# A change to a kernel

A Trainium2 kernel in raw Bass. Each change is traced through the code before it is run; then its result is given, and at the end why.

## The inputs

From the reference program:

~~~python
kernel_name = 'mk_gnn_ffn_d1_gnn_r16_3cc95a'
~~~

The reference program's inputs, by name, type and shape:

~~~text
x: float32 [625, 768]
src: int32 [10000]
dst: int32 [10000]
L0_gnn_W1: float32 [768, 768]
L0_gnn_b1: float32 [768]
L0_gnn_W2: float32 [768, 768]
L0_gnn_b2: float32 [768]
L0_ffn_ln1_g: float32 [768]
L0_ffn_ln1_b: float32 [768]
L0_ffn_ln2_g: float32 [768]
L0_ffn_ln2_b: float32 [768]
L0_ffn_Wq: float32 [12, 768, 64]
L0_ffn_Wk: float32 [12, 768, 64]
L0_ffn_Wv: float32 [12, 768, 64]
L0_ffn_Wp: float32 [768, 768]
L0_ffn_bp: float32 [768]
L0_ffn_Wg: float32 [768, 8]
L0_ffn_W1: float32 [8, 768, 3072]
L0_ffn_b1: float32 [8, 3072]
L0_ffn_W2: float32 [8, 3072, 768]
L0_ffn_b2: float32 [8, 768]
~~~

## The kernel

This version passes the check below. Parts that the changes do not touch are left out, as marked.

~~~python
from contextlib import ExitStack
import concourse.bass as bass
from concourse import mybir
F32 = mybir.dt.float32
F32R = mybir.dt.float32r
BF16 = mybir.dt.bfloat16
F16 = mybir.dt.float16
I32 = mybir.dt.int32
U32 = mybir.dt.uint32
ALU = mybir.AluOpType
ACT = mybir.ActivationFunctionType
AX = mybir.AxisListType.X
N, D = 625, 768
NE = 10000
H, HS = 12, 64
E, DF = 8, 3072
EPS = 1e-5
P = 125
C = N // P
HALF = 314
NP = 2 * HALF
DC = D // 128
HB = D // 2
# ... lines 24 to 30 left out
CAP = 128
K_OVER = N // CAP
TILES = E + K_OVER
CH = 3 * D
FCH = DF // (CH // DC)
FW = CH // DC
JW = FW // 128
SCH = 2 * FCH
# ... lines 39 to 45 stand in the diff
RAWS = 4
GNN1, GNN2, WV, WP = range(4)
FRONT = 8
F_SLOTS, F_RAWS = 3, 2
F_SLOT = (0, 1, 2, 0, 1, 2, 0, 1)
# ... lines 51 to 54 left out
PLACE_COL = (0, D, 0, D, 2 * D, 2 * D)
# ... lines 56 to 64 left out
E_SLOT = 2
# ... lines 66 to 70 left out
P1_BANK = (6, 0, 2, 6, 4)
PR = P + 2
ONE_COL = N + 1
DEG_BANK = 5
EARLY_X = 3
# ... lines 76 to 83 stand in the diff
def build(nc, x, src, dst, gW1, gb1, gW2, gb2, ln1_g, ln1_b, ln2_g, ln2_b,
          Wq, Wk, Wv, Wp, bp, Wg, W1, b1, W2, b2, out):
    ctx = ExitStack()
    with ctx:
        def sb(name, shape, dt, stack=ctx):
            return stack.enter_context(nc.sbuf_tensor(name, shape, dt))
        def sem(name):
            return ctx.enter_context(nc.semaphore(name))
# ... lines 92 to 99 left out
        x1_d = nc.dram_tensor("x1_d", (N, D), F32, kind="Internal").ap()
        xf_d = nc.dram_tensor("xf_d", (N, D), F32, kind="Internal").ap()
        hs_d = nc.dram_tensor("hs_d", ((TILES + 1) * CAP, D), F32, kind="Internal").ap()
        ys_d = nc.dram_tensor("ys_d", ((TILES + 1) * CAP, D), F32, kind="Internal").ap()
        ident = sb("ident", [128, 128], F32)
        cmask = sb("cmask", [P, (C - 1) * P + 126], F32)
        before = sb("before", [P, P], BF16)
# ... lines 107 to 111 left out
        lnT = sb("lnT", [128, 4 * DC], F32)
        rows = sb("rows", [4 * DC, 128], F32)
        b1T = sb("b1T", [128, E * DF // 128], F32)
# ... lines 115 to 119 left out
        bc = [sb(f"bc{i}", [128, D], F32) for i in range(2)]
# ... lines 121 to 139 left out
        wtok = sb("wtok", [P, C], F32)
        eidx = sb("eidx", [P, C], I32)
# ... lines 142 to 145 left out
        raw = [sb(f"raw{i}", [128, CH], F32) for i in range(F_RAWS)]
        whi = [sb(f"whi{i}", [128, CH], F32R) for i in range(F_SLOTS - 1)]
        wlo = [sb(f"wlo{i}", [128, CH], F32R) for i in range(F_SLOTS - 1)]
        RW = region("rw", 2 * CH,
                    [("h0", [P, C, D], F32)],
                    [("whi2", [128, CH], F32R), ("wlo2", [128, CH], F32R)],
                    [("k0h", [128, NP], F32R), ("k0l", [128, NP], F32R), ("kgap", [128, 2 * CH - 4 * NP - 16], F32),
                     ("k1h", [128, NP], F32R), ("k1l", [128, NP], F32R)],
                    [("xfb", [P, C, D], F32)])
        h0, xfb = RW["h0"], RW["xfb"]
        whi.append(RW["whi2"])
        wlo.append(RW["wlo2"])
        RB = 7680
        R0 = region("r0", RB,
                    [("xTh", [128, DC, NP], F32R), ("xTl", [128, DC, NP], F32R)],
                    [("h1h", [P, C, D], F32R), ("h1l", [P, C, D], F32R)],
                    [("xf", [P, C, D], F32), ("n1", [P, C, D], F32)],
                    [("qh", [128, PAIRS, NP], F32R), ("ql", [128, PAIRS, NP], F32R)],
                    [("whi3", [128, CH], F32R), ("wlo3", [128, CH], F32R),
                     ("hs", [128, D], F32), ("hgf", [128, DC, CAP], F32),
                     ("hgh", [128, DC, CAP], F32R), ("hgl", [128, DC, CAP], F32R)])
        R1 = region("r1", RB,
                    [("S", [PR, C, NP], I32), ("ohs", [P, EU, NP], BF16), ("ohd", [P, EU, HALF], BF16)],
                    [("h0h", [P, C, D], F32R), ("h0l", [P, C, D], F32R)],
                    [("agh", [128, DC, NP], F32R), ("agl", [128, DC, NP], F32R)],
                    [("hTh", [128, DC, NP], F32R), ("hTl", [128, DC, NP], F32R)],
                    [("raw2", [128, CH], F32), ("raw3", [128, CH], F32),
                     ("hid", [128, 2, FW], F32), ("bia", [128, 2, JW, CAP], F32), ("ysb", [128, D], F32),
                     ("tp", [P, E, E], F32), ("oh0", [P, C, CAP], F32)])
        R2 = region("r2", RB + 608,
# ... lines 176 to 179 left out
                    [("pr", [P, PRS, NP - 2], F32), ("pTh", [P, 2, C, 2 * P], F32R), ("pTl", [P, 2, C, 2 * P], F32R)],
                    [("x2", [P, C, D], F32), ("base", [P, C, D], F32),
                     ("rt", [P, 10, 48], F32), ("iotac", [P, CAP], F32)])
        R3 = region("r3", RB,
                    [("xs", [P, C, D], F32), ("tmp", [P, 2, D], F32),
# ... lines 185 to 192 stand in the diff
        whi += [R0["whi3"]]
        wlo += [R0["wlo3"]]
        whi, wlo = ([t[(n + E_SLOT) % SLOTS] for n in range(SLOTS)] for t in (whi, wlo))
        S, ohs, ohd = R1["S"], R1["ohs"], R1["ohd"]
# ... lines 197 to 205 left out
        hs, hgf, hg = R0["hs"], R0["hgf"], (R0["hgh"], R0["hgl"])
# ... lines 207 to 210 left out
        k_ = [(RW["k0h"], RW["k0l"]), (RW["k1h"], RW["k1l"])]
        x2, base = R2["x2"], R2["base"]
        xs, tmp, b1r = R3["xs"], R3["tmp"], R3["b1r"]
        aff = (R2["aff0"], R2["aff1"])
# ... lines 215 to 224 stand in the diff
        def wide(b, rows_):
            return ps[0:rows_, b:b + 2, 0:HB]
        def halves(t):
            return t.rearrange("p (a b) -> p a b", a=2)
        def blocks(b, rows_, n, width=128):
            flat = ps[0:rows_, b:b + 2, :].rearrange("p a b -> p (a b)")
            return flat[:, 0:n * 128].rearrange("p (n w) -> p n w", w=128)[:, :, 0:width]
        def turned_part(u):
            nb = min(u // 2 % C + 1, 4)
            return ps[0:P, 4 + (u // (2 * C) + u) % 2, 0:512].rearrange("p (n w) -> p n w", w=128)[:, 0:nb, 0:P]
        def pT_part(t, u):
            return t[:, u // 2 % 2, 0:min(u // 2 % C + 1, 4), P * (u % 2):P * (u % 2 + 1)]
        def last_turned(m):
            return ps[0:P, 4 + m % 2, 0:256].rearrange("p (n w) -> p n w", w=128)[:, :, 0:P]
        def pT_last(t, m):
            return t[:, (C * m + 4) % 2, 4, :].rearrange("p (n w) -> p n w", w=P)
        def score_bank(u):
            c, r = u // 2 % C, u % 2
            return 2 * r if c == 4 else 2 * (c % 2) + r
        def score_rows(u):
            b = score_bank(u)
            if u // 2 % C < 4:
                return ps[0:P, b, :]
# ... lines 248 to 264 left out
        def place(p, tensors):
            return [t[:, PLACE_COL[p]:PLACE_COL[p] + D] for t in tensors[PLACE_SLOT[p]]]
        def raw_unit(j):
            return raw[j % RAW_PLACES // 3][:, j % 3 * D:(j % 3 + 1) * D]
# ... lines 269 to 285 left out
        s_raw = [sem(f"raw_in{i}") for i in range(RAWS)]
# ... lines 287 to 308 left out
        s_tr, s_trh, s_trl, s_pv, s_pvh, s_pvl = (sem(n) for n in (
            "probs_turned", "probs_hi", "probs_lo", "heads_done", "heads_hi", "heads_lo"))
        s_wp, s_x2, s_base, s_n2, s_x2T, s_h2T, s_gate = (sem(n) for n in (
            "attn_projected", "x2_made", "base_made", "n2_made", "x2_turned", "h2T_made", "gates_done"))
# ... lines 313 to 324 stand in the diff
        s_ohe, s_ohT, s_ohl, s_yhalf, s_yh, s_yl, s_sel, s_yin = (sem(n) for n in (
            "last_expert_marked", "marks_turned", "marks_ready", "last_y_half", "last_y_hi", "last_y_lo", "last_y_spread",
            "other_y_added"))
        s_yev, s_yst, s_zt, s_fin, s_out = (sem(n) for n in ("y_read", "y_stored", "zeros_made", "out_made", "out_stored"))
# ... lines 329 to 368 left out
        FULL = [raw_value(FRONT - 2), raw_value(FRONT - 1), 0, 0]
        block = ctx.enter_context(nc.Block())
        @block.sync
        def _(sp):
# ... lines 373 to 378 left out
            def front(n):
                m, half = divmod(n, 2)
                r = raw[n % F_RAWS]
                if m == WV:
                    for c in range(3):
                        sp.dma_start(wview(r)[:, c, :].rearrange("p (h s) -> p h s", h=H),
                                     head(mats[m])[3 * half + c]).then_inc(s_raw[n % F_RAWS], 16)
                else:
                    sp.dma_start(wview(r), mat(mats[m])[:, 3 * half:3 * half + 3, :]
                                 ).then_inc(s_raw[n % F_RAWS], 16)
# ... lines 389 to 404 left out
            def weights(e, t):
                for n in range(SCH):
                    if not isinstance(t, int) or n >= RAWS:
                        sp.wait_ge(s_mlo, SCH * t + n + 1 - RAWS)
# ... lines 409 to 413 left out
                    if n < FCH:
                        sp.dma_start(r[:, :].rearrange("p (c f) -> p c f", c=DC),
                                     W1v[e, :, :, n * FW:(n + 1) * FW]).then_inc(s_raw[n % RAWS], 16)
                    else:
                        sp.dma_start(wview(r), W2v[e, :, JW * (n - FCH):JW * (n - FCH + 1), :]
                                     ).then_inc(s_raw[n % RAWS], 16)
# ... lines 420 to 424 left out
            for c in range(C):
                sp.wait_ge(s_fin, FIN_ORDER.index((c, 1)) + 1)
                r0, r1 = PARTS[0]
                sp.dma_start(tok(out)[r0:r1, c, :], base[r0:r1, c, :]).then_inc(s_out, 16)
            with sp.If(n_over > 0):
# ... lines 430 to 433 left out
                for c in range(C):
                    sp.wait_ge(s_fin2, c + 1)
                    for r0, r1 in PARTS:
                        sp.dma_start(tok(out)[r0:r1, c, :], base[r0:r1, c, :]).then_inc(s_out2, 16)
# ... lines 438 to 440 left out
        def _(g):
            step = Count(g, s_pool)
            gp = nc.gpsimd
            gp.iota(iota16[:, :], pattern=[[1, 626]], base=0, channel_multiplier=0,
                    allow_small_or_imprecise_dtypes=True).then_inc(s_iota, 1)
            step(gp.memset(ident[:, :], 0.0))
            gp.affine_select(out=ident[:, :], in_=ident[:, :], compare_op=ALU.not_equal, fill=1.0,
                             base=0, pattern=[[-1, 128]], channel_multiplier=1).then_inc(s_const, 1)
            gp.memset(onesb[:, :], 1.0).then_inc(s_const, 1)
            step(gp.memset(cmask[:, :], 0.0))
            gp.affine_select(out=cmask[:, (C - 1) * P:], in_=cmask[:, (C - 1) * P:], compare_op=ALU.is_ge, fill=-1e30,
                             base=0, pattern=[[-1, 126]], channel_multiplier=1).then_inc(s_const, 1)
            step(gp.memset(before[:, :], 1.0))
            gp.affine_select(out=before[:, :], in_=before[:, :], compare_op=ALU.is_gt, fill=0.0,
                             base=0, pattern=[[1, P]], channel_multiplier=-1).then_inc(s_const, 1)
            gp.iota(shift8[:, :], pattern=[[-CAP, E]], base=CAP * (E - 1), channel_multiplier=0,
                    allow_small_or_imprecise_dtypes=True).then_inc(s_const, 1)
            step(gp.memset(tri8[:, :, :], float(CAP)))
            gp.affine_select(out=tri8[:, :, :], in_=tri8[:, :, :], compare_op=ALU.is_gt, fill=0.0,
                             base=0, pattern=[[1, E], [-1, E]], channel_multiplier=0).then_inc(s_const, 1)
            gp.iota(iota8[:, :], pattern=[[1, E]], base=0, channel_multiplier=0,
                    allow_small_or_imprecise_dtypes=True).then_inc(s_const, 1)
            gp.iota(capk[:, :], pattern=[[CAP, K_OVER]], base=CAP, channel_multiplier=0,
                    allow_small_or_imprecise_dtypes=True).then_inc(s_const, 1)
            g.wait_ge(s_x, 32)
            for i, a in enumerate((gb1, gb2)):
                g.dma_start(bc[i][:, :], row(a).broadcast_to((128, D))).then_inc(s_bc, 16)
            g.wait_ge(s_bc, 32)
            g.wait_ge(s_xb, C)
            g.dma_start(bc[1][:, :], row(bp).broadcast_to((128, D))).then_inc(s_bp, 16)
            g.wait_ge(s_bp, 16)
            for c in range(C):
                g.wait_ge(s_n1, c + 1)
                gp.tensor_tensor(xf[:, c, :], xf[:, c, :], bc[1][0:P, :], ALU.add).then_inc(s_xfb, 1)
# ... lines 475 to 481 stand in the diff
            for t in range(TILES + 1):
                g.dma_start(hs_d[t * CAP:(t + 1) * CAP, :], bc[0][0:CAP, :]).then_inc(s_zero, 16)
            for t in range(E, TILES + 1):
                g.dma_start(ys_d[t * CAP:(t + 1) * CAP, :], bc[0][0:CAP, :]).then_inc(s_zero, 16)
            g.dma_start(ys_d[0:CAP, :], bc[0][0:CAP, :]).then_inc(s_yst, 16)
# ... lines 487 to 492 left out
            gp.iota(iotac[:, :], pattern=[[1, CAP]], base=0, channel_multiplier=0,
# ... lines 494 to 496 left out
            for r0, r1 in PARTS:
                g.dma_start(base[r0:r1, :, :], tok(x1_d)[r0:r1, :, :]).then_inc(s_x1ld, 16)
            g.wait_ge(s_x1ld, 32)
            for c in range(C):
                g.wait_ge(s_x2, c + 1)
                gp.tensor_tensor(base[:, c, :], base[:, c, :], x2[:, c, :], ALU.add).then_inc(s_base, 1)
# ... lines 503 to 505 left out
            for c in range(C):
                g.indirect_dma_start(out=hs_d[:, :], out_offset=bass.IndirectOffsetOnAxis(ap=slot[:, c:c + 1], axis=0),
                                     in_=n2[:, c, :], in_offset=None).then_inc(s_scat, 16)
            def next_in(t):
                g.wait_ge(s_hgT, t + 1)
                g.dma_start(hs[0:CAP, :], hs_d[bass.ds((t + 1) * CAP, CAP), :]).then_inc(s_hs, 16)
            def y_out(t):
                g.wait_ge(s_yev, 2 * t)
                g.dma_start(ys_d[bass.ds(t * CAP, CAP), :], ysb[0:CAP, :]).then_inc(s_yst, 16)
            def y_back(c, at):
                g.indirect_dma_start(out=x2[:, c, :], out_offset=None, in_=ys_d[:, :],
                                     in_offset=bass.IndirectOffsetOnAxis(ap=at[:, c:c + 1], axis=0)
# ... lines 518 to 527 stand in the diff
            for c in range(C):
                y_back(c, slot1)
            for c in range(C):
                g.wait_ge(s_yg[c], 16)
            n_over = g.value_load(over[0:1, 0:1], min_val=0, max_val=K_OVER)
# ... lines 533 to 544 left out
        def _(a):
            act = nc.scalar
            def hi(out_, in_, s, func=ACT.Copy):
                act.activation(out_, in_, func).then_inc(s, 1)
# ... lines 549 to 553 left out
            def front(n):
                if n >= F_SLOTS:
                    a.wait_ge(*slot_free(n))
                a.wait_ge(s_raw[n % F_RAWS], raw_value(n))
                hi(front_w[F_SLOT[n]][0][:, :], raw[n % F_RAWS][:, :], s_fhi)
            for i, w in enumerate((ln1_g, ln1_b, ln2_g, ln2_b)):
# ... lines 560 to 565 left out
            for c in range(C):
                act.activation(h0[:, c, :], xs[:, c, :], ACT.Identity, accum_out=lsum[:, c:c + 1]).then_inc(s_lsum, 1)
            def centred(c):
                if c >= 2:
                    a.wait_ge(s_xtr, 2 * c - 2)
                act.activation(tmp[:, c % 2, :], xs[:, c, :], ACT.Identity, bias=nmean[:, c:c + 1]).then_inc(s_xc, 1)
# ... lines 572 to 574 left out
            def counts(g):
                a.wait_ge(s_ohused, BOUNDS[g + 1])
                act.activation(cint[g][:, :, :], ps[0:PR, 0:C, 0:HALF], ACT.Copy).then_inc(s_cint, 1)
            def h0_out(c):
                a.wait_ge(s_p1, c + 1)
                act.activation(halves(h0[:, c, :]), wide(P1_BANK[c], P), ACT.Copy).then_inc(s_hev, 1)
# ... lines 581 to 602 left out
            act.activation(lnT[:, :], ps[:, 4, 0:4 * DC], ACT.Copy).then_inc(s_miscev, 1)
            act.activation(b1T[:, :], ps[:, 4, 128:320], ACT.Copy).then_inc(s_miscev, 1)
            a.wait_ge(s_S, 2)
            for c in range(C):
                act.activation(Sd[0][:, c, :], S[:, c, :], ACT.Copy).then_inc(s_Shi, 1)
# ... lines 608 to 611 left out
            for c in range(C):
# ... lines 613 to 615 left out
                act.activation(h0p[0][:, c, :], h0[:, c, :], ACT.Identity, scale=rx[:, 1, c:c + 1]).then_inc(s_h0h, 1)
# ... lines 617 to 625 left out
            def h_turned(c):
# ... lines 627 to 629 left out
                for m in range(DC):
                    act.activation(aff[c % 2][:, m, :], blocks(2 * (c % 2), 128, DC, P)[:, m, :], ACT.Identity,
                                   scale=lnT[:, m:m + 1], bias=lnT[:, DC + m:DC + m + 1]).then_inc(s_aff, 1)
# ... lines 633 to 677 left out
            def wp_hi(k):
# ... lines 679 to 681 left out
                a.wait_ge(s_raw[n], raw_value(2 * WP + n))
                hi(place(p, front_w)[0], raw[n][:, PLACE_COL[p]:PLACE_COL[p] + D], s_fhi)
            def split_hi(n, t):
                if isinstance(t, int) and n < SLOTS:
                    a.wait_ge(*USED[WP])
                else:
                    a.wait_ge(s_used, SCH * t + n + 1 - SLOTS)
                a.wait_ge(s_raw[n % RAWS], (SCH // RAWS * 16) * t + FULL[n % RAWS] + 16 * (n // RAWS + 1))
                hi(whi[n % SLOTS][:, :], raw[n % RAWS][:, :], s_mhi)
            def exponent(u):
                n = score_cols(u)
                a.wait_ge(s_mx, u + 1)
                act.activation(pr[:, u % PRS, 0:n], pr[:, u % PRS, 0:n], ACT.Exp, bias=negmax[:, u % 4, :],
                               scale=-1.0, accum_out=ssum[:, u // 2 % 2, u % 2:u % 2 + 1]).then_inc(s_ex, 1)
            def normed(u):
                n = (u // 2 % C + 1) * P
                a.wait_ge(s_rs, u // 2 + 1)
                act.activation(pr[:, u % PRS, 0:n], pr[:, u % PRS, 0:n], ACT.Copy,
                               scale=rsum[:, u // 2 % 2, u % 2:u % 2 + 1]).then_inc(s_nm[1], 1)
            def turned(u):
# ... lines 702 to 704 left out
                hi(pT_part(pT[0], u), turned_part(u), s_trh)
            def heads_out(t):
                a.wait_ge(s_pv, t + 1)
                for u in (2 * t, 2 * t + 1):
                    hi(heads_home(q[0], u), heads_part(u), s_pvh)
            for i in range(STEPS + 3):
# ... lines 711 to 721 left out
                if 1 <= i <= STEPS and i % C == 0:
                    a.wait_ge(s_tr5, i // C)
                    hi(pT_last(pT[0], i // C - 1), last_turned(i // C - 1), s_trh5)
# ... lines 725 to 732 left out
            def h2_turned(c):
                a.wait_ge(s_x2T, c + 1)
                for m0, m1 in ((0, 4), (4, DC)):
                    act.activation(h2T[:, m0:m1, c * P:(c + 1) * P], blocks(0, 128, DC, P)[:, m0:m1, :], ACT.Copy
                                   ).then_inc(s_h2T, 1)
            for c in range(C):
                if c:
                    h2_turned(c - 1)
# ... lines 741 to 747 stand in the diff
            split_hi(2, 0)
            def tile_part(n_in, part):
                a.wait_ge(s_hgT, n_in)
                for m in part:
                    act.activation(hgf[:, m, :], blocks(6, 128, DC, CAP)[:, m, :], ACT.Identity,
                                   scale=lnT[:, 2 * DC + m:2 * DC + m + 1],
                                   bias=lnT[:, 3 * DC + m:3 * DC + m + 1]).then_inc(s_hga, 1)
# ... lines 755 to 768 stand in the diff
            def y_read(t):
                a.wait_ge(s_used, SCH * t)
                a.wait_ge(s_yst, 16 * t)
                act.activation(ysb[0:CAP, 0:HB], ps[0:CAP, 4, 0:HB], ACT.Copy).then_inc(s_yev, 1)
            def tile(t, first=False):
                for k in range(SCH):
                    if k == 0 and not first:
                        for n in range(AHEAD):
                            split_hi(n, t)
                        y_read(t)
                    if k + AHEAD < SCH and not (first and k == 0):
                        split_hi(k + AHEAD, t)
                    if 1 <= k <= FCH:
                        a.wait_ge(s_used, SCH * t + k)
                        if k >= 3:
                            a.wait_ge(s_hidT, FCH * t + k - 2)
                        act.activation(hid[0:CAP, (k - 1) % 2, :], ps[0:CAP, (k - 1) % 2, 0:FW], ACT.Copy
                                       ).then_inc(s_hidev, 1)
                    if 2 <= k <= FCH + 1:
                        a.wait_ge(s_bia, FCH * t + k - 1)
                        if first and k - 2 == OVER_N2:
                            a.wait_ge(s_scat, 16 * C)
# ... lines 791 to 797 stand in the diff
                    if k == max(TILE_STEPS):
                        tile_hi(DC * t + 2 * DC - EARLY)
# ... lines 800 to 808 stand in the diff
            for c in range(C):
                a.wait_ge(s_fin, FIN_ORDER.index((c, 1)) + 1)
                r0, r1 = PARTS[1]
                a.dma_start(tok(out)[r0:r1, c, :], base[r0:r1, c, :]).then_inc(s_out, 16)
# ... lines 813 to 820 left out
        def _(d):
            dve = nc.vector
            step = Count(d, s_vec)
            def lo(out_, in_, hi_, s, relu=False):
                if relu:
                    dve.scalar_tensor_tensor(out_, in_, 0.0, hi_, ALU.max, ALU.subtract).then_inc(s, 1)
                else:
                    dve.tensor_tensor(out_, in_, hi_, ALU.subtract).then_inc(s, 1)
            def front(n):
                d.wait_ge(s_fhi, n + 1)
                w_hi, w_lo = front_w[F_SLOT[n]]
                lo(w_lo[:, :], raw[n % F_RAWS][:, :], w_hi[:, :], s_flo)
            def front_quarter(i):
# ... lines 834 to 836 left out
                cols = slice(k * CH // 4, (k + 1) * CH // 4)
                ins = dve.tensor_tensor(w_lo[:, cols], raw[n][:, cols], w_hi[:, cols], ALU.subtract)
                if k == 3:
                    ins.then_inc(s_flo, 1)
            def rsqrt(in_, by, op, out_, n, per=None):
# ... lines 842 to 844 left out
                else:
                    dve.tensor_scalar(var[:, 0:n], in_, per, by, ALU.mult, op).then_inc(s_var, 1)
                d.wait_ge(s_root, rsqrts[0])
                step(dve.reciprocal(root[:, 0:n], root[:, 0:n]))
                step(dve.scalar_tensor_tensor(newt[:, 0:n], root[:, 0:n], -0.5, root[:, 0:n], ALU.mult, ALU.mult))
# ... lines 850 to 865 left out
            def onehots(i):
# ... lines 867 to 870 left out
                dve.tensor_scalar(ohd[:, j, :], iota16[:, 0:HALF], ef[:, 3, i:i + 1], ef[:, 2, i:i + 1],
                                  ALU.is_equal, ALU.mult).then_inc(s_oh, 1)
# ... lines 873 to 879 left out
            for i in range(EC):
                onehots(i)
                if i == MEANS_AT:
                    d.wait_ge(s_lsum, C)
                    dve.tensor_scalar(nmean[:, :], lsum[:, :], -1.0 / D, None, ALU.mult).then_inc(s_nmean, 1)
# ... lines 885 to 898 left out
            dve.tensor_copy(last_row[:, :], ident[0:PR, PR - 1:PR + 1]).then_inc(s_ones, 1)
# ... lines 900 to 906 left out
            def x_plus_b2(c):
                dve.tensor_tensor(xs[:, c, :], xs[:, c, :], bc[1][0:P, :], ALU.add).then_inc(s_xb, 1)
# ... lines 909 to 920 left out
            dve.tensor_tensor(rx[:, 1, :], rx[:, 0, :], dinv[:, :], ALU.mult).then_inc(s_dinv, 1)
            d.wait_ge(s_dinv, 1)
            for c in range(C):
# ... lines 924 to 929 left out
                dve.scalar_tensor_tensor(h0p[1][:, c, :], h0[:, c, :], rx[:, 1, c:c + 1], h0p[0][:, c, :],
                                         ALU.mult, ALU.subtract).then_inc(s_h0l, 1)
# ... lines 932 to 934 left out
            for c in range(C):
# ... lines 936 to 938 left out
                dve.scalar_tensor_tensor(tmp[:, c % 2, :].rearrange("p (a b) -> p a b", a=2), wide(2 * (c % 4), P),
                                         dinv[:, c:c + 1], bc[0][0:P, :].rearrange("p (a b) -> p a b", a=2),
                                         ALU.mult, ALU.add).then_inc(s_tb, 1)
# ... lines 942 to 963 left out
            for i in range(C + 1):
                if i < C:
                    d.wait_ge(s_xw, i + 1)
                    dve.scalar_tensor_tensor(xs[:, i, :].rearrange("p (a b) -> p a b", a=2), wide(4 + 2 * (i % 2), P),
                                             dinv[:, i:i + 1], xs[:, i, :].rearrange("p (a b) -> p a b", a=2),
                                             ALU.mult, ALU.add).then_inc(s_x1, 1)
# ... lines 970 to 1030 left out
            def maximum(u):
# ... lines 1032 to 1037 left out
                dve.tensor_tensor_reduce(pr[:, u % PRS, 0:n], score_rows(u)[:, 0:n],
                                         cmask[:, (C - 1 - c) * P:(C - 1 - c) * P + n], -(float(D) ** -0.5), 1e38,
                                         ALU.add, ALU.min, negmax[:, u % 4, :]).then_inc(s_mx, 1)
            def normed(u):
                n = (u // 2 % C + 1) * P
                dve.tensor_scalar(pr[:, u % PRS, 0:n], pr[:, u % PRS, 0:n], rsum[:, u // 2 % 2, u % 2:u % 2 + 1], None,
                                  ALU.mult).then_inc(s_nm[0], 1)
# ... lines 1045 to 1053 left out
            for i in range(STEPS + 3):
# ... lines 1055 to 1070 left out
                if 1 <= i <= STEPS:
# ... lines 1072 to 1074 left out
                    if i % C == 0:
                        d.wait_ge(s_trh5, i // C)
                        lo(pT_last(pT[1], i // C - 1), last_turned(i // C - 1), pT_last(pT[0], i // C - 1), s_trl5)
# ... lines 1078 to 1086 left out
            def split_lo(n, t):
                d.wait_ge(s_mhi, SCH * t + n + 1)
                lo(wlo[n % SLOTS][:, :], raw[n % RAWS][:, :], whi[n % SLOTS][:, :], s_mlo)
            d.wait_ge(s_xfld, 64)
            for c in range(C):
                d.wait_ge(s_wp, c + 1)
                dve.tensor_tensor(x2[:, c, :].rearrange("p (a b) -> p a b", a=2), wide(WP_BANK[c], P),
                                  xfb[:, c, :].rearrange("p (a b) -> p a b", a=2), ALU.add).then_inc(s_x2, 1)
                d.wait_ge(s_x2, c + 1)
                norm(c, n2[:, c, :], x2[:, c, :]).then_inc(s_n2, 1)
            across = lambda v_: v_.rearrange("p (o e) -> p o e", o=1).broadcast_to((P, C, E))
            down = lambda v_: v_.rearrange("p (c o) -> p c o", o=1).broadcast_to((P, C, E))
# ... lines 1099 to 1104 stand in the diff
            ix8 = rt[:, 2, 0:C * E].rearrange("p (c e) -> p c e", e=E).bitcast(U32)
            ohe = rt[:, 3, 0:C * E].rearrange("p (c e) -> p c e", e=E)
            ef5 = rt[:, 6, 8:8 + C]
            step(dve.tensor_tensor(lg, ps[0:P, 2, 0:C * E].rearrange("p (c e) -> p c e", e=E), shift_, ALU.subtract))
            step(dve.tensor_tensor(lg, lg, down(rstd2[:, :]), ALU.mult))
            step(dve.tensor_tensor(lg, lg, across(gbias[:, 0:E]), ALU.add))
# ... lines 1111 to 1116 left out
            dve.tensor_tensor(rt[:, 6, 0:C], mx8[:, :, 0], mx8[:, :, 0], ALU.subtract)
            dve.tensor_copy(eidx[:, :], ix8[:, :, 0])
            step(dve.tensor_copy(ef5, ix8[:, :, 0]))
            ohb = rt[:, 4, 0:C * E // 2].bitcast(BF16).rearrange("p (c e) -> p c e", e=E)
            for to in (ohb, ohe):
                last = dve.tensor_tensor(to, iota8[:, :].rearrange("p (o e) -> p o e", o=1).broadcast_to((P, C, E)),
                                         ef5.rearrange("p (c o) -> p c o", o=1).broadcast_to((P, C, E)), ALU.is_equal)
                last.then_inc(s_oh8, 1)
            d.wait_ge(s_oh8, 2)
# ... lines 1126 to 1132 stand in the diff
            nov = rt[:, 5, 0:E]
            ovend = rt[:, 5, 8:8 + E]
            ovb = rt[:, 5, 16:16 + E]
            rank = rt[:, 5, 24:24 + C]
            own = rt[:, 5, 32:32 + C]
            far = rt[:, 5, 40:40 + C]
            kk = rt[:, 6, 16:16 + C]
            away = rt[:, 6, 24:24 + C]
            home = rt[:, 9, 0:C]
            tk = rt[:, 8, 0:E * K_OVER].rearrange("p (e k) -> p e k", k=K_OVER)
            ok = rt[0:1, 4, 0:E * K_OVER].rearrange("p (s e) -> p s e", e=E)
            prod = rt[:, 0, 0:C * E].rearrange("p (c e) -> p c e", e=E)
            dve.tensor_tensor(tk, cnt.rearrange("p (e o) -> p e o", o=1).broadcast_to((P, E, K_OVER)),
                              capk[:, :].rearrange("p (o k) -> p o k", o=1).broadcast_to((P, E, K_OVER)), ALU.is_gt)
            step(dve.tensor_tensor(prod, rank8, ohe, ALU.mult))
            dve.reduce_sum(nov, tk, AX)
            step(dve.reduce_sum(rank, prod, AX))
            dve.tensor_tensor(tp[:, :, :], tri8[:, :, :],
                              nov.rearrange("p (o e) -> p o e", o=1).broadcast_to((P, E, E)), ALU.mult)
            step(dve.scalar_tensor_tensor(own, ef5, float(CAP), rank, ALU.mult, ALU.add))
            d.wait_ge(s_iotac, 1)
            for c in range(C):
                dve.tensor_scalar(oh0[:, c, :], iotac[:, :], own[:, c:c + 1], None, ALU.is_equal).then_inc(s_oh0, 1)
# ... lines 1156 to 1158 left out
            dve.tensor_tensor(tp[:, 0, :], ovb, shift8[:, :], ALU.add)
            step(dve.scalar_tensor_tensor(ovend, ovb, 1.0 / CAP, nov, ALU.mult, ALU.add))
            step(dve.tensor_tensor(prod, ohe, tp[:, 0:1, :].broadcast_to((P, C, E)), ALU.mult))
            step(dve.reduce_sum(kk, prod, AX))
            step(dve.tensor_tensor(kk, kk, far, ALU.mult))
            step(dve.tensor_tensor(home, own, kk, ALU.add))
            dve.tensor_copy(slot[:, :], home).then_inc(s_slot, 1)
            dve.tensor_scalar(slot1[:, :], home, float(CAP), None, ALU.add)
            step(dve.scalar_tensor_tensor(away, home, float(CAP), far, ALU.add, ALU.mult))
# ... lines 1168 to 1172 left out
            step(dve.reduce_sum(rt[0:1, 6, 32:32 + K_OVER], ok, AX))
            step(dve.tensor_scalar(rt[0:1, 6, 32:32 + K_OVER], rt[0:1, 6, 32:32 + K_OVER], float(E - 1), None, ALU.min))
            dve.tensor_copy(over[0:1, 1:1 + K_OVER], rt[0:1, 6, 32:32 + K_OVER]).then_inc(s_route, 1)
            def tile_in(n_h):
                d.wait_ge(s_hgh, n_h)
                lo(hg[1][:, :, :], hgf[:, :, :], hg[0][:, :, :], s_hgl)
            split_lo(1, 0)
            split_lo(2, 0)
            d.wait_ge(s_eh, 1)
            lo(hg[1][:, 0:EARLY, :], hgf[:, 0:EARLY, :], hg[0][:, 0:EARLY, :], s_el)
            d.wait_ge(s_hgh, 1)
            lo(hg[1][:, EARLY:DC, :], hgf[:, EARLY:DC, :], hg[0][:, EARLY:DC, :], s_hgl)
            for c in range(C):
                dve.tensor_scalar(oh0[:, c, :], iotac[:, :], float(CAP * (E - 1)), home[:, c:c + 1],
                                  ALU.add, ALU.is_equal).then_inc(s_ohe, 1)
            split_lo(3, 0)
            def y_read(t):
                d.wait_ge(s_used, SCH * t)
                d.wait_ge(s_yst, 16 * t)
                dve.tensor_copy(ysb[0:CAP, HB:D], ps[0:CAP, 5, 0:HB]).then_inc(s_yev, 1)
            def tile(e, t, first=False):
                for k in range(SCH):
                    if k == 0 and not first:
                        for n in range(2):
                            split_lo(n, t)
                        y_read(t)
                    if 2 <= k <= FCH + 1:
                        d.wait_ge(s_hidT, FCH * t + k - 1)
                        bcol = b1T[:, bass.ds(e * (DF // 128) + JW * (k - 2), JW)]
                        dve.tensor_tensor(bia[:, k % 2, :, :], blocks(2 + k % 2, 128, JW, CAP),
                                          bcol.rearrange("p (j o) -> p j o", o=1).broadcast_to((128, JW, CAP)),
                                          ALU.add).then_inc(s_bia, 1)
                    if k + 2 < SCH and not (first and k < 2):
                        split_lo(k + 2, t)
                    if 2 <= k <= FCH + 1:
                        d.wait_ge(s_hTh2, FCH * t + k - 1)
# ... lines 1209 to 1233 stand in the diff
                bv = base[:, c, half * HB:(half + 1) * HB]
                dve.scalar_tensor_tensor(bv, ps[0:P, LAST_BANK[c] + half, 0:HB], wtok[:, c:c + 1], bv,
                                         ALU.mult, ALU.add).then_inc(s_fin, 1)
            n_over = d.value_load(over[0:1, 0:1], min_val=0, max_val=K_OVER)
            with d.If(n_over > 0):
                d.wait_ge(s_fin, 2 * C)
                with d.Fori(0, K_OVER) as s:
                    e = d.value_load(over[0:1, bass.ds(s + 1, 1)], min_val=0, max_val=E - 1)
# ... lines 1242 to 1244 left out
                for c in range(C):
                    d.wait_ge(s_yg[c], 32)
                    dve.scalar_tensor_tensor(base[:, c, :], x2[:, c, :], wtok[:, c:c + 1], base[:, c, :],
                                             ALU.mult, ALU.add).then_inc(s_fin2, 1)
        @block.tensor
        def _(pe):
            mm = nc.tensor.matmul
            def wpart(n, c):
                return [wview(t)[:, c % 3, :] for t in front_w[F_SLOT[n + c // 3]]]
            def rows_product(lhs, n, c, bank, ready=None, between=None):
                for m in range(DC):
# ... lines 1256 to 1259 left out
                    for half in range(2):
                        lp = [t[:, m, c * P:(c + 1) * P] for t in lhs]
                        wp = [t[:, half * HB:(half + 1) * HB] for t in wpart(n, m)]
                        for i, (l, rr) in enumerate(pairs(lp, wp)):
                            ins = mm(ps[0:P, bank + half, 0:HB], l, rr,
                                     start=m == 0 and i == 0, stop=m == DC - 1 and i == 2)
                return ins
            def keep_busy(n, left, right, bank=7):
                for _ in range(n):
                    mm(ps[0:left.shape[-1], bank, 0:right.shape[-1]], left, right, start=True, stop=True)
# ... lines 1270 to 1322 left out
            mm(ps[0:1, 0, 0:2], big[:, 0:1], onesb[:, 0:2], start=True, stop=True).then_inc(s_bigs, 1)
# ... lines 1324 to 1548 left out
            fill(TURN_BUSY, 3)
            turn_x2(C - 1)
            gate_products(C - 2)
            fill(GATE_BUSY, 3)
            gate_products(C - 1).then_inc(s_gate, 1)
            keep_busy(RANK_BUSY, held[:, 0:128], held[:, 0:512], 3)
            pe.wait_ge(s_oh8, 1)
            ohb = rt[:, 4, 0:C * E // 2].bitcast(BF16).rearrange("p (c e) -> p c e", e=E)
            for c in range(C):
                for b in range(c + 1):
                    mm(ps[0:P, 3, c * E:(c + 1) * E], before[:, :] if b == c else onesb[:, :], ohb[:, b, :],
                       start=b == 0, stop=b == c)
            for b in range(C):
                ins = mm(ps[0:P, 3, C * E:(C + 1) * E], onesb[:, :], ohb[:, b, :], start=b == 0, stop=b == C - 1)
            ins.then_inc(s_rank, 1)
            def tile_in(came, n_in, n_read):
# ... lines 1565 to 1567 left out
                for m in range(DC):
                    ins = nc.tensor.transpose(blocks(6, 128, DC, CAP)[:, m, :], hs[0:CAP, m * 128:(m + 1) * 128],
                                              ident[0:CAP, 0:CAP])
                ins.then_inc(s_hgT, 1)
            keep_busy(CHOICE_BUSY, held[:, 0:128], held[:, 0:512], 4)
            pe.wait_ge(s_oh0, C)
            pe.wait_ge(s_n2, C)
            for m in range(DC):
# ... lines 1576 to 1590 stand in the diff
                def turn_hid(k):
                    pe.wait_ge(s_hidev, FCH * t + k + 1)
                    if not first or k >= 2:
                        pe.wait_ge(s_bia, FCH * t + k - 1)
                    for j in range(JW):
                        ins = nc.tensor.transpose(blocks(2 + k % 2, 128, JW, CAP)[:, j, :],
                                                  hid[0:CAP, k % 2, j * 128:(j + 1) * 128], ident[0:CAP, 0:CAP])
                    ins.then_inc(s_hidT, 1)
                for k in range(FCH):
                    pe.wait_ge(s_mlo, SCH * t + k + 1)
                    if not first or k >= 2:
                        pe.wait_ge(s_hidev, FCH * t + k - 1)
                    i = k % SLOTS
                    for m in range(DC):
                        if first and k == 0 and m == EARLY:
                            pe.wait_ge(s_hgl, 1)
                        wp = [w[i][:, m * FW:(m + 1) * FW] for w in (whi, wlo)]
                        lp = [g_[:, m, :] for g_ in hg]
                        for j, (l, rr) in enumerate(pairs(lp, wp)):
                            ins = mm(ps[0:CAP, k % 2, 0:FW], l, rr, start=m == 0 and j == 0, stop=m == DC - 1 and j == 2)
                    ins.then_inc(s_used, 1)
                    if k:
                        turn_hid(k - 1)
# ... lines 1614 to 1620 stand in the diff
                    pe.wait_ge(s_mlo, SCH * t + FCH + k + 1)
                    pe.wait_ge(s_hTl2, FCH * t + k + 1)
                    i = (FCH + k) % SLOTS
                    for half in range(2):
                        for j in range(JW):
                            wp = [w_[:, j, half * HB:(half + 1) * HB] for w_ in (wview(whi[i]), wview(wlo[i]))]
                            lp = [hTT_part(i2, k)[:, j, :] for i2 in range(2)]
                            for jj, (l, rr) in enumerate(pairs(lp, wp)):
                                ins = mm(ps[0:CAP, 4 + half, 0:HB], l, rr, start=k == 0 and j == 0 and jj == 0,
                                         stop=k == FCH - 1 and j == JW - 1 and jj == 2)
                        if k == FCH - 1 and half == 0:
                            ins.then_inc(s_yhalf, 1)
                    ins.then_inc(s_used, 1)
                    if k == 0:
                        turn_hid(FCH - 1)
                    if k == 1:
                        tile_in(s_hs, 16 * t + 16, t + 1)
# ... lines 1638 to 1657 stand in the diff
            for c in range(3, C):
# ... lines 1659 to 1665 stand in the diff
            with pe.If(n_over > 0):
                pe.wait_ge(s_fin, 2 * C)
                with pe.Fori(0, K_OVER) as s:
                    tile(s + E)
_INS = ["x", "src", "dst", "L0_gnn_W1", "L0_gnn_b1", "L0_gnn_W2", "L0_gnn_b2", "L0_ffn_ln1_g", "L0_ffn_ln1_b",
        "L0_ffn_ln2_g", "L0_ffn_ln2_b", "L0_ffn_Wq", "L0_ffn_Wk", "L0_ffn_Wv", "L0_ffn_Wp", "L0_ffn_bp",
        "L0_ffn_Wg", "L0_ffn_W1", "L0_ffn_b1", "L0_ffn_W2", "L0_ffn_b2"]
def kernel(**inputs):
# ... lines 1674 to 1683 left out
    out = nc.dram_tensor("out_x", (N, D), F32, kind="ExternalOutput").ap()
# ... lines 1685 to 1687 left out
~~~

## The check

Each version is built for the chip and then run in the instruction-level simulator with its race detector on. The run must end, and the outputs must be finite and agree with the reference within bounds. A version can fail by a data race, a semaphore race, a deadlock, NaN or inf, wrong values, a read of memory that it has not written, or a refusal by the build. The simulator fills memory that was never written with NaN and refuses most reads of bytes that still belong to an earlier tile.

## Change 1, to the kernel above

~~~diff
--- before.py
+++ after.py
@@ -39,7 +39,8 @@
 AHEAD = 3
 LAST_BANK = (0, 2, 6, 4, 0)
 FIN_ORDER = ((0, 0), (1, 0), (2, 0), (0, 1), (1, 1), (2, 1), (3, 0), (3, 1), (4, 0), (4, 1))
-Y_BACK_AT = 10
+Y_BACK_AT = 8
+B2_AT = 9
 OVER_N2 = 5
 TILE_STEPS = {FCH + 2: (0, 1), FCH + 3: (2, 3), FCH + 4: (4, 5)}
 SLOTS = 4
@@ -76,8 +77,8 @@
 STEPS = PAIRS * C
 PRS = 5
 SHORT = 2
-TURN_BUSY, GATE_BUSY, RANK_BUSY, CHOICE_BUSY = 3, 3, 8, 12
-EARLY = 4
+TURN_BUSY, GATE_BUSY, RANK_BUSY, CHOICE_BUSY = 3, 3, 8, 9
+EARLY = 3
 def pairs(hi_lo_a, hi_lo_b):
     (ah, al), (bh, bl) = hi_lo_a, hi_lo_b
     return ((ah, bh), (ah, bl), (al, bh))
@@ -185,8 +186,8 @@
                      ("b1r", [96, 2, 128], F32)],
                     [("vh", [P, C, D], F32R), ("vl", [P, C, D], F32R)],
                     [("n2", [P, C, D], F32), ("h2T", [128, DC, NP], F32)],
-                    [("oh7T", [128, C, P], F32R), ("oh8T", [128, C, P], F32R),
-                     ("r3pad", [128, RB - 2 * C * P - 2 * DF // 128 * CAP], F32),
+                    [("oh7T", [128, C, P], F32R),
+                     ("r3pad", [128, RB - C * P - 2 * DF // 128 * CAP], F32),
                      ("hTT", [128, FCH, 2, JW, CAP], F32R)])
         raw += [R1["raw2"], R1["raw3"]]
         front_w = [(whi[i], wlo[i]) for i in range(F_SLOTS)]
@@ -215,10 +216,9 @@
         v = (R3["vh"], R3["vl"])
         n2, h2T = R3["n2"], R3["h2T"]
         rt, tp, iotac, oh0 = R2["rt"], R1["tp"], R2["iotac"], R1["oh0"]
-        oh7T, oh8T, hTT = R3["oh7T"], R3["oh8T"], R3["hTT"]
+        oh7T, hTT = R3["oh7T"], R3["hTT"]
         def hTT_part(i, n):
             return hTT[:, FCH - 1 - n, i, :, :]
-        b2h, b2l = whi[1][0:E, 0:D], wlo[1][0:E, 0:D]
         ps = ctx.enter_context(nc.psum_tensor("ps", [128, 8, 512], F32))
         def two(b, rows_=128):
             return ps[0:rows_, b:b + 2, 0:HALF]
@@ -313,12 +313,13 @@
         s_wgs, s_gb, s_gbr = sem("gate_weights_scaled"), sem("gate_bias_done"), sem("gate_bias_read")
         s_slot, s_oh8, s_rank, s_route = sem("rows_chosen"), sem("choice_made"), sem("ranks_done"), sem("routed")
         s_scat = sem("tokens_sent")
-        s_b2in, s_b2h, s_b2l = sem("b2_in"), sem("b2_hi"), sem("b2_lo")
+        s_b2in, s_b2 = sem("b2_rows_in"), sem("b2_rows_added")
         s_pick, s_ea, s_eh, s_el = (sem(n) for n in (
             "first_blocks_picked", "first_blocks_scaled", "first_blocks_hi", "first_blocks_lo"))
         s_iotac, s_oh0, s_hs, s_hgT, s_hga, s_hgh, s_hgl = (sem(n) for n in (
             "slots_numbered", "first_tile_chosen", "tile_in", "tile_turned", "tile_scaled", "tile_hi", "tile_lo"))
         s_used, s_mhi, s_mlo = (sem(n) for n in ("chunks_used", "expert_hi", "expert_lo"))
+        s_mhalf = sem("first_expert_half_hi")
         s_hidev, s_hidT, s_bia, s_hTh2, s_hTl2 = (sem(n) for n in (
             "hid_read", "hid_turned", "hid_biased", "hidT_hi", "hidT_lo"))
         s_yg = [sem(f"y_back{c}") for c in range(C)]
@@ -475,7 +476,6 @@
             g.wait_ge(s_xfb, C)
             for r0, r1 in PARTS:
                 g.dma_start(tok(xf_d)[r0:r1, :, :], xf[r0:r1, :, :]).then_inc(s_xfst, 16)
-            g.dma_start(bc[1][0:E, :], b2[:, :]).then_inc(s_b2in, 16)
             g.wait_ge(s_pj, C + 4)
             gp.memset(bc[0][:, :], 0.0).then_inc(s_zt, 1)
             g.wait_ge(s_zt, 1)
@@ -518,10 +518,15 @@
                                      ).then_inc(s_yg[c], 16)
             g.wait_ge(s_scat, 16 * C)
             next_in(0)
+            g.wait_ge(s_base, C)
+            for c in range(C):
+                g.indirect_dma_start(out=x2[:, c, :], out_offset=None, in_=b2[:, :],
+                                     in_offset=bass.IndirectOffsetOnAxis(ap=eidx[:, c:c + 1], axis=0)
+                                     ).then_inc(s_b2in, 16)
             with g.Fori(1, E) as t:
                 next_in(t)
                 y_out(t)
-            g.wait_ge(s_base, C)
+            g.wait_ge(s_b2, C)
             g.wait_ge(s_route, 1)
             g.wait_ge(s_yst, 16 * E)
             g.wait_ge(s_used, SCH * (E - 1) + Y_BACK_AT)
@@ -741,7 +746,9 @@
                 root_of()
             h2_turned(C - 1)
             a.wait_ge(s_x2, C)
-            split_hi(0, 0)
+            a.wait_ge(s_raw[0], FULL[0] + 16)
+            act.activation(whi[0][:, 0:CH // 2], raw[0][:, 0:CH // 2], ACT.Copy).then_inc(s_mhalf, 1)
+            hi(whi[0][:, CH // 2:CH], raw[0][:, CH // 2:CH], s_mhi)
             a.wait_ge(s_oh8, 1)
             act.activation(rt[:, 7, 0:C], rt[:, 6, 0:C], ACT.Exp).then_inc(s_act, 1)
             split_hi(1, 0)
@@ -755,14 +762,21 @@
             def tile_hi(n_a):
                 a.wait_ge(s_hga, n_a)
                 hi(hg[0][:, :, :], hgf[:, :, :], s_hgh)
-            a.wait_ge(s_pick, 1)
             for m in range(EARLY):
+                a.wait_ge(s_pick, m + 1)
                 act.activation(hgf[:, m, :], blocks(6, 128, DC, CAP)[:, m, :], ACT.Identity,
                                scale=lnT[:, 2 * DC + m:2 * DC + m + 1],
                                bias=lnT[:, 3 * DC + m:3 * DC + m + 1]).then_inc(s_ea, 1)
             a.wait_ge(s_ea, EARLY)
             hi(hg[0][:, 0:EARLY, :], hgf[:, 0:EARLY, :], s_eh)
-            tile_part(1, range(EARLY, DC))
+            for m in range(EARLY, DC):
+                if m < DC - 1:
+                    a.wait_ge(s_pick, m + 1)
+                    act.activation(hgf[:, m, :], blocks(6, 128, DC, CAP)[:, m, :], ACT.Identity,
+                                   scale=lnT[:, 2 * DC + m:2 * DC + m + 1],
+                                   bias=lnT[:, 3 * DC + m:3 * DC + m + 1]).then_inc(s_hga, 1)
+                else:
+                    tile_part(1, (m,))
             a.wait_ge(s_hga, DC - EARLY)
             hi(hg[0][:, EARLY:DC, :], hgf[:, EARLY:DC, :], s_hgh)
             split_hi(3, 0)
@@ -791,7 +805,6 @@
                         hi(hTT_part(0, k - 2), bia[:, k % 2, :, :], s_hTh2, ACT.Relu)
                     if first and k - 2 == OVER_N2:
                         a.wait_ge(s_ohT, 1)
-                        hi(oh8T[0:E, :, :], blocks(4, E, C, P), s_ohl)
                         hi(oh7T[:, :, :], blocks(6, 128, C, P), s_ohl)
                     if k in TILE_STEPS:
                         tile_part(t + 2, TILE_STEPS[k])
@@ -800,9 +813,6 @@
             tile(0, first=True)
             with a.Fori(1, E) as t:
                 tile(t)
-            a.wait_ge(s_b2in, 16)
-            a.wait_ge(s_used, SCH * (E - 1) + FCH + 6)
-            hi(b2h, bc[1][0:E, :], s_b2h)
             for half in range(2):
                 a.wait_ge(*((s_used, SCH * E) if half else (s_yhalf, E)))
                 hi(whi[0][0:CAP, half * HB:(half + 1) * HB], ps[0:CAP, 4 + half, 0:HB], s_yh)
@@ -1099,6 +1109,8 @@
             shift_ = rt[:, 9, 8:8 + C * E].rearrange("p (c e) -> p c e", e=E)
             d.wait_ge(s_gbr, 1)
             step(dve.tensor_tensor(shift_, down(mv2[:, :, 0]), across(gbias[:, E:2 * E]), ALU.mult))
+            d.wait_ge(s_mhalf, 1)
+            dve.tensor_tensor(wlo[0][:, 0:CH // 2], raw[0][:, 0:CH // 2], whi[0][:, 0:CH // 2], ALU.subtract)
             d.wait_ge(s_gate, 1)
             lg = rt[:, 0, 0:C * E].rearrange("p (c e) -> p c e", e=E)
             mx8 = rt[:, 1, 0:C * E].rearrange("p (c e) -> p c e", e=E)
@@ -1126,7 +1138,8 @@
             d.wait_ge(s_act, 1)
             step(dve.reciprocal(rt[:, 7, 8:8 + C], rt[:, 7, 0:C]))
             dve.tensor_tensor(wtok[:, :], rt[:, 7, 0:C], rt[:, 7, 8:8 + C], ALU.mult)
-            split_lo(0, 0)
+            d.wait_ge(s_mhi, 1)
+            lo(wlo[0][:, CH // 2:CH], raw[0][:, CH // 2:CH], whi[0][:, CH // 2:CH], s_mlo)
             d.wait_ge(s_rank, 1)
             rank8 = ps[0:P, 3, 0:C * E].rearrange("p (c e) -> p c e", e=E)
             cnt = ps[0:P, 3, C * E:C * E + E]
@@ -1209,25 +1222,28 @@
                         if first and k - 2 == OVER_N2:
                             d.wait_ge(s_scat, 16 * C)
                         lo(hTT_part(1, k - 2), bia[:, k % 2, :, :], hTT_part(0, k - 2), s_hTl2, relu=True)
+                    if first and B2_AT <= k < B2_AT + C:
+                        c = k - B2_AT
+                        d.wait_ge(s_b2in, 16 * C)
+                        d.wait_ge(s_base, C)
+                        dve.scalar_tensor_tensor(base[:, c, :], x2[:, c, :], wtok[:, c:c + 1], base[:, c, :],
+                                                 ALU.mult, ALU.add).then_inc(s_b2, 1)
                     if k == max(TILE_STEPS) + 1:
                         tile_in(t + 2)
             tile(0, 0, first=True)
             with d.Fori(1, E) as t:
                 tile(t, t)
-            d.wait_ge(s_b2h, 1)
-            lo(b2l, bc[1][0:E, :], b2h, s_b2l)
-            d.wait_ge(s_base, C)
+            d.wait_ge(s_b2, C)
             def others_y(c):
                 d.wait_ge(s_yg[c], 16)
                 dve.scalar_tensor_tensor(base[:, c, :], x2[:, c, :], wtok[:, c:c + 1], base[:, c, :],
                                          ALU.mult, ALU.add).then_inc(s_yin, 1)
-            for c in range(C - 1):
+            for c in range(C):
                 others_y(c)
             for half in range(2):
                 d.wait_ge(s_yh, half + 1)
                 part = slice(half * HB, (half + 1) * HB)
                 lo(wlo[0][0:CAP, part], ps[0:CAP, 4 + half, 0:HB], whi[0][0:CAP, part], s_yl)
-            others_y(C - 1)
             d.wait_ge(s_yin, C)
             for n, (c, half) in enumerate(FIN_ORDER):
                 d.wait_ge(s_sel, n + 1)
@@ -1576,15 +1592,13 @@
                 for c in range(C):
                     ins = mm(blocks(6, 128, DC, CAP)[:, m, :], n2[:, c, m * 128:(m + 1) * 128], oh0[:, c, :],
                              start=c == 0, stop=c == C - 1)
-                if m == EARLY - 1:
+                if m < DC - 1:
                     ins.then_inc(s_pick, 1)
             ins.then_inc(s_hgT, 1)
             def marks_turned():
                 pe.wait_ge(s_ohe, C)
                 for c in range(C):
-                    nc.tensor.transpose(blocks(6, 128, C, P)[:, c, :], oh0[:, c, :], ident[0:P, 0:P])
-                for c in range(C):
-                    ins = nc.tensor.transpose(blocks(4, E, C, P)[:, c, :], rt[:, 3, c * E:(c + 1) * E], ident[0:P, 0:P])
+                    ins = nc.tensor.transpose(blocks(6, 128, C, P)[:, c, :], oh0[:, c, :], ident[0:P, 0:P])
                 ins.then_inc(s_ohT, 1)
             def tile(t, first=False):
                 pe.wait_ge(*((s_el, 1) if first else (s_hgl, t + 1)))
@@ -1614,7 +1628,7 @@
                     if first and k == 1:
                         marks_turned()
                 if first:
-                    pe.wait_ge(s_ohl, 2)
+                    pe.wait_ge(s_ohl, 1)
                 else:
                     pe.wait_ge(s_yev, 2 * t)
                 for k in range(FCH):
@@ -1638,20 +1652,13 @@
             tile(0, first=True)
             with pe.Fori(1, E) as t:
                 tile(t)
-            def bias_y(c, half):
-                for i, t in enumerate((b2h, b2l)):
-                    mm(ps[0:P, LAST_BANK[c] + half, 0:HB], oh8T[0:E, c, :], t[:, half * HB:(half + 1) * HB],
-                       start=i == 0, stop=False)
             def spread_y(c, half):
                 for i, t in enumerate((whi[0], wlo[0])):
                     ins = mm(ps[0:P, LAST_BANK[c] + half, 0:HB], oh7T[:, c, :], t[0:CAP, half * HB:(half + 1) * HB],
-                             start=False, stop=i == 1)
+                             start=i == 0, stop=i == 1)
                 return ins
-            pe.wait_ge(s_b2l, 1)
             pe.wait_ge(s_hga, DC * (E + 1) - EARLY)
             for half in range(2):
-                for c in range(3):
-                    bias_y(c, half)
                 pe.wait_ge(s_yl, half + 1)
                 for c in range(3):
                     spread_y(c, half).then_inc(s_sel, 1)
@@ -1659,7 +1666,6 @@
                 for half in range(2):
                     if c == C - 1:
                         pe.wait_ge(s_fin, FIN_ORDER.index((0, half)) + 1)
-                    bias_y(c, half)
                     spread_y(c, half).then_inc(s_sel, 1)
             pe.wait_ge(s_route, 1)
             n_over = pe.value_load(over[0:1, 0:1], min_val=0, max_val=K_OVER)
~~~

### Trace

1. Hunks, in order.
- Constants: Y_BACK_AT 10 to 8, new B2_AT = 9, CHOICE_BUSY 12 to 9, EARLY 4 to 3.
- R3: oh8T dropped, r3pad enlarged. The names oh8T, b2h and b2l go.
- Semaphores: s_b2h and s_b2l go; s_b2 and s_mhalf arrive; s_b2in is reused.
- GpSimd: the load of b2 into bc[1] goes. Five indirect gathers of b2 rows by eidx into x2 arrive, after s_base. The later s_base wait becomes s_b2.
- ACT: split_hi(0, 0) becomes two halves (s_mhalf, s_mhi). The first-tile reads of PSUM banks 6 and 7 wait on s_pick per block, block 5 on s_hgT. The oh8T copy and b2 split go.
- DVE: the low half of chunk 0 moves before s_gate; b2 adds enter tile 0 at k = 9..13; the b2 split goes; others_y runs for all C before the y split.
- PE: s_pick after each block m < 5; marks_turned loses its bank 4 part; s_ohl 2 becomes 1; bias_y goes; spread_y starts its own group.

2. R3 layout. C*P = 625 words, hTT = 2*3072//128*128 = 6144, so the pad is 7680 - 625 - 6144 = 911. Before it was 7680 - 1250 - 6144 = 286.

3. Constants. FW = 2304/6 = 384, FCH = 8, SCH = 16. B2_AT gives k = 9..13, all inside the 16 trips, and c = 0..4. s_b2 reaches 5 = C.

4. Does the gather overwrite x2 while something still reads it? Readers are the GpSimd base adds, the DVE norm, and PE's turns of x2. `g.wait_ge(s_base, C)` covers the first. `g.wait_ge(s_scat, 16 * C)` follows the scatter of n2 by slot, and slot is computed after s_gate, which follows the turns and norms. `next_in(0)` also waits s_hgT 1, which PE issues after s_n2 C. The overwrite is ordered.

5. Is eidx ready? `dve.tensor_copy(eidx[:, :], ix8[:, :, 0])` carries no increment, but DVE is a strict FIFO and the following ops carry steps. The s_slot copy comes many waited instructions later, so the completed scatters lie behind it. eidx is I32 [P, C], b2 rows are D wide, the destination is 125 partitions by D: shapes agree.

6. Do the b2 adds hang or race? DVE at k = 9 waits s_b2in 80 and s_base 5. The five gathers sum to exactly 80 and the wait is for the total, so no partial count passes. GpSimd needs only s_scat, s_hgT 1 and s_base before them, none of which follows DVE's k = 9. x2 is overwritten by y_back only after `g.wait_ge(s_b2, C)`. others_y re-reads base after `d.wait_ge(s_b2, C)`. Values: every token gets wtok * b2[expert] once, as the removed bias_y gave through wtok at the end.

7. Chunk 0 halves. The removed USED[WP] wait: is whi[0] free? After the rotation by E_SLOT = 2, whi[0] is RW's whi2, over xfb and k. ACT keeps `a.wait_ge(s_x2, C)`, and x2 waits s_wp, so xfb readers and the Wp products are finished. DVE writes the wlo[0] half after s_mhalf, so it is behind the same wait. The first DVE half carries no increment, but the second, later on the FIFO, increments s_mlo to 1; PE waits that. `d.wait_ge(s_mhi, 1)` orders the second half. Does DVE waiting on s_mhalf before s_gate hang? ACT reaches it after h2_turned(C - 1), which needs only x2 and PE turns. The raw[0] load's preceding lines are partly left out; the printed waits show no cycle.

8. Counts with EARLY = 3. s_ea: 3. s_hga in the first tile: m = 3, 4, 5 gives 3 = DC - EARLY. tile_hi at t = 0 waits 12 - 3 = 9 = 3 + 6. At the end 3 + 8*6 = 51 = DC*(E + 1) - EARLY = 54 - 3. s_pick reaches 5, the last wait is m = 4 for 5, and m = 5 takes s_hgT. Counts close.

9. The per-block picks: which bank does each block lie in? `blocks(6, 128, DC, CAP)` flattens banks 6 and 7 in 128-word blocks: m = 0..3 fill bank 6 (4 * 128 = 512 fp32), m = 4, 5 lie in bank 7. Before, ACT began after `m == EARLY - 1` with EARLY = 4, that is after block 3, so PE was already in bank 7 when ACT read bank 6; and tile_part read bank 7 after s_hgT.

10. Now PE increments s_pick to 1 after block 0 and goes straight on to block 1: five matmuls into bank 6, columns 128..255, with nothing waiting on ACT. ACT passes `a.wait_ge(s_pick, m + 1)` with 1 and reads bank 6, columns 0..127, all 128 partitions. No line orders ACT's read of block 0 with PE's writes of blocks 1..3. Likewise ACT's read of block 4 may meet block 5 in bank 7. The bytes are disjoint and `start` clears only bits, so the values in the block stay right. The Trainium skill's PSUM page, however, states that TensorE writing and ScalarE reading one bank in one quadrant at once raises PSUM_COLLISION, disjoint columns included.

11. Could ACT arrive late enough? ACT first runs split_hi(1, 0) and split_hi(2, 0), which might delay it past the picks on some schedule. No semaphore guarantees it: PE's picks wait s_oh0 and s_n2, ACT's waits name only s_pick. A detector that goes by ordering sees the pair unordered in any timing.

12. Tail. marks_turned writes banks 6 and 7 after s_ohe, which DVE issues after s_hgh 1, so ACT's reads are finished. PE then waits s_ohl 1, matching the single oh7T copy. spread_y has start at i == 0 and stop at i == 1. Banks 0 and 2 were last read before s_yl; bank 6 is covered by s_hga 51. ACT's write of whi[0] waits s_yhalf E, after the slot's last use at chunk 12. others_y before the y split needs only the GpSimd gathers, which do not follow the y split. No fault here.

13. Weighing. Semaphore counts, the new gather and the bias arithmetic close. The one open place is bank 6 (and bank 7): ACT reads an early block while PE writes the next blocks of the same bank, unordered. The forecast is a PSUM bank conflict. The doubt is whether the check treats disjoint columns of one bank as a conflict.

Verdict before the run: it fails with a data race (chance of passing: 36 in 100).

### Result

The version failed with a data race.

~~~text
PsumBankConflict: PSUM bank conflict (core 0): Activation READ(ps) and the earlier PE WRITE(ps) both use PSUM bank 6, partitions 0-31, and nothing orders them: the earlier instruction is PE instruction #2642 and engine Activation is only synchronized with PE instructions through #2632.
Prior Instruction I-7424 :  PE Matmult out=[dt.float32@ps_set+3328:[[4096, 128], [1, 128]]] in=[dt.float32@oh0_set+512:[[640, 125], [1, 128]], dt.float32@n2_set+3328:[[3840, 125], [1, 128]]] start_tensor_calc=False stop_tensor_calc=True tile_size=(128, 128) tile_position=(0, 0)  update:S[first_blocks_picked]++1
Current Instruction I-1513 : ACT Activation wait:S[first_blocks_picked]>=1 out=[dt.float32@hgf_set:[[768, 128], [1, 128]]] in=[dt.float32@ps_set+3072:[[4096, 128], [1, 128]], dt.float32@lnT_set+18:[[24, 128], [1, 1]], dt.float32@lnT_set+12:[[24, 128], [1, 1]], 0] func=ActivationFunctionType.Identity  update:S[first_blocks_scaled]++1
~~~

## Trying a fix

Step 10 found this. PE #2632 is block 0's last product, the `s_pick` increment ACT's wait counts; #2642 is block 2's, ten matmuls later, in bank 6. ACT needs all four blocks first, and `s_hgT` before reading block 4, since block 5 shares bank 7.

~~~diff
--- before.py
+++ after.py
@@ -764,5 +764,5 @@
                 hi(hg[0][:, :, :], hgf[:, :, :], s_hgh)
             for m in range(EARLY):
-                a.wait_ge(s_pick, m + 1)
+                a.wait_ge(s_pick, 4)
                 act.activation(hgf[:, m, :], blocks(6, 128, DC, CAP)[:, m, :], ACT.Identity,
                                scale=lnT[:, 2 * DC + m:2 * DC + m + 1],
@@ -771,6 +771,6 @@
             hi(hg[0][:, 0:EARLY, :], hgf[:, 0:EARLY, :], s_eh)
             for m in range(EARLY, DC):
-                if m < DC - 1:
-                    a.wait_ge(s_pick, m + 1)
+                if m < 4:
+                    a.wait_ge(s_pick, 4)
                     act.activation(hgf[:, m, :], blocks(6, 128, DC, CAP)[:, m, :], ACT.Identity,
                                    scale=lnT[:, 2 * DC + m:2 * DC + m + 1],
~~~

Blocks 0 to 3 are read only after bank 6 is complete, blocks 4 and 5 only after `s_hgT`. `s_hga` still gains 3 and `s_ea` 3. The fifth `s_pick` increment goes uncounted but follows the four counted ones on PE. PE waits for no read between the picks, so no cycle arises. The remaining doubt is a second fault in the new gathers or the halved chunk 0, whose neighbouring lines are partly left out. Chance of passing: 85 in 100.

The patched version passed the check.

The run confirms that reading bank 6 after the fourth `s_pick` and bank 7 after `s_hgT` passes, so the patch cures the fault; it was not run on a chip. No run tested the bank 7 hunk alone. Given up is the overlap of ACT's reads with PE's later blocks inside a bank. `EARLY = 3`, the gathers and the halved chunk 0 stay. PE's fifth `s_pick` increment now serves no wait.

## Why change 1 failed

The deciding rule is on the Trainium skill's PSUM page: a TensorE write and a ScalarE read must not meet in one bank and quadrant, disjoint columns included. Before the change, `if m == EARLY - 1:` with `EARLY = 4` signalled once bank 6 was complete, and `tile_part` read bank 7 after `s_hgT`.

A chip would be harmed wherever the accesses overlap: `PSUM_COLLISION` and mostly wrong data for the reader.

The trace in hindsight. The forecast was right, and steps 9 and 10 decided it; both hold. The recounts of steps 6 and 8 hold as well. The result settles step 13's doubt, since disjoint columns of one bank count as a conflict, and step 11's, since the check reports the missing order. Step 10's second pair, block 4 read while block 5 is written in bank 7, was not reached by the failing run; the patched version does not have it, because both blocks are read after `s_hgT`. Step 7 rests partly on left-out lines for the load of raw[0].

To carry over. When a completion signal on matmuls is made finer so that another engine can read PSUM earlier, work out the bank and the quadrants of every block, and check that no later write of the producer in that bank and those quadrants is left unordered with the read.
